# A change to a kernel

A Trainium2 kernel in raw Bass. Each change is traced through the code before it is run; then its result is given, and at the end why.

## The inputs

From the reference program:

~~~python
kernel_name = 'mk_adj_preln_d2_adj_r2_9ce8bd'
~~~

The reference program's inputs, by name, type and shape:

~~~text
x: float32 [2048, 512]
adj: float32 [2048, 2048]
L1_gnn_adj_scaling_factor: float32 []
L1_gnn_weight: float32 [512, 512]
L1_gnn_wgt_alpha: float32 []
L1_gnn_act_alpha: float32 []
L1_gnn_act_alpha2: float32 []
~~~

## The kernel

This version passes the check below. Lines that stand in the diff are not repeated here, as marked.

~~~python
from contextlib import ExitStack
import concourse.bass as bass
from concourse import mybir
ALU = mybir.AluOpType
ACT = mybir.ActivationFunctionType
AX_X = mybir.AxisListType.X
F32 = mybir.dt.float32
F32R = mybir.dt.float32r
BF16 = mybir.dt.bfloat16
P = 128
GROUP = 4
RING = 2
STAGE = 4
LN_EPS = 1e-5
ACT_LEVELS = 15.0
WGT_LEVELS = 7.0
ROUND = 12582912.0
FREE = 1
TINY = 2.0 ** -100
def chain_plans(starts):
    plans = {"act": {}, "dve": {}, "pe": {}}
    for j, s in enumerate(starts):
        for eng, parts in (("dve", ((s, 0), (s + 1, 1), (s + 2, 2), (s + 6, 3))),
                           ("act", ((s, 0), (s + 1, 1), (s + 4, 2), (s + 6, 3))),
                           ("pe", ((s + 2, 2), (s + 4, 3)))):
            for k, part in parts:
                plans[eng].setdefault(k, []).append((j, part))
    return plans
def wait_for(eng, sem, value):
    if isinstance(value, int) and value <= 0:
        return
    eng.wait_ge(sem, value)
def gnn_layers_kernel(
    nc: bass.Bass,
    x: bass.AP,
    adj: bass.AP,
    weight: bass.AP,
    params: bass.AP,
    out: bass.AP,
):
    N, D = x.shape
    NB = N // P
    NG = NB // GROUP
    DC = D // P
    GC = GROUP * P
    STEPS = NG * NB
    assert N % (P * GROUP) == 0 and D == 512 and NB == NG * GROUP and DC == GROUP
    u_dram = nc.dram_tensor("u_scratch", [N, D], F32).ap()
    x1_dram = nc.dram_tensor("x1_scratch", [N, D], F32).ap()
    adj_rows = adj.rearrange("(k p) n -> p k n", p=P)
    x_rows = x.rearrange("(k p) d -> p k d", p=P)
    u_rows = u_dram.rearrange("(k p) d -> p k d", p=P)
    x1_rows = x1_dram.rearrange("(k p) d -> p k d", p=P)
    out_rows = out.rearrange("(k p) d -> p k d", p=P)
    w_rows = weight.rearrange("(c p) n -> p c n", p=P)
    plans = chain_plans([1, 4, 6, 9])
    last_plans = chain_plans([1, 3, 5, 7])
    LINKS_LAYERNORM = 6
    LINKS_CHAINS = 10 * GROUP
    with ExitStack() as ctx:
        def sb(name, shape, dt, where=ctx):
            return where.enter_context(nc.sbuf_tensor(name, shape, dt))
        def pb(name, shape, dt):
            return ctx.enter_context(nc.psum_tensor(name, shape, dt))
        def sem(name):
            return ctx.enter_context(nc.semaphore(name))
        adjT = sb("adjT", [P, NB, N], F32)
        with ExitStack() as left:
            vec = sb("vec", [P, NB, D], F32, left)
        sq_wide = sb("sq_wide", [P, NB, D], F32R)
        wq = sb("wq", [P, DC, D], BF16)
        ident16 = sb("ident16", [P, P], BF16)
        par = sb("par", [P, 4], F32)
        ipar = sb("ipar", [P, 4], F32)
        delta = sb("delta", [P, 4], F32)
        kappa = sb("kappa", [P, 1], F32)
        dinv = sb("dinv", [P, NB], F32)
        stats = sb("stats", [P, GROUP, 6], F32)
        mv = sb("mv", [P, GROUP, 2], F32)
        var_ = sb("var_", [P, NB], F32)
        root = sb("root", [P, NB], F32)
# ... lines 82 to 113 stand in the diff
        a_loaded = [sem(f"a_loaded{i}") for i in range(STAGE)]
        ident_made = sem("ident_made")
        ident_zeroed = sem("ident_zeroed")
        ones_made = sem("ones_made")
        a_rowsummed = sem("a_rowsummed")
        bank_filled = [sem(f"bank_filled{i}") for i in range(GROUP)]
        bank_drained = [sem(f"bank_drained{i}") for i in range(GROUP)]
        w_stat = sem("w_stat")
        w_total = sem("w_total")
        w_mean = sem("w_mean")
        var_made = sem("var_made")
# ... lines 125 to 130 stand in the diff
        b_loaded = [sem(f"b_loaded{i}") for i in range(STAGE)]
        b_formed = sem("b_formed")
        hi_made = sem("hi_made")
        lo_made = sem("lo_made")
        vhi_made = sem("vhi_made")
        vlo_made = sem("vlo_made")
        steps_done = sem("steps_done")
        acc_ready = sem("acc_ready")
        acc_drained = sem("acc_drained")
        u_made = sem("u_made")
        u_stored = sem("u_stored")
        u_loaded = [sem(f"u_loaded{i}") for i in range(NG)]
        xr_loaded = [sem(f"xr_loaded{i}") for i in range(GROUP)]
        x1_stored = [sem(f"x1_stored{i}") for i in range(GROUP)]
        x1_loaded = [sem(f"x1_loaded{i}") for i in range(GROUP)]
        out_stored = [sem(f"out_stored{i}") for i in range(GROUP)]
        h2_made = sem("h2_made")
        h2q_made = sem("h2q_made")
        h2qT_ready = sem("h2qT_ready")
# ... lines 150 to 168 stand in the diff
                    wait_for(sp, a_rowsummed, piece - STAGE + 1)
# ... lines 170 to 181 stand in the diff
                    wait_for(sp, lo_made, step(0, q, k) - STAGE + 1)
                    sp.dma_start(b_stage[:, k % STAGE, :],
                                 adj_rows[:, k, bass.ds(q * GC, GC)]).then_inc(b_loaded[k % STAGE], 16)
                    if k == 7 and not (isinstance(q, int) and q == 0):
                        store_u(q - 1)
            def store_u(q):
                sp.wait_ge(u_made, GROUP * (q + 1))
                sp.dma_start(u_rows[:, bass.ds(q * GROUP, GROUP), :], rows[:, :, :]).then_inc(u_stored, 16)
            load_b(0)
            with sp.Fori(1, NG) as q:
                load_b(q)
            for g in range(NG - 1):
                sp.wait_ge(vlo_made, step(0, NG - 1, GROUP * (g + 1)))
                sp.wait_ge(vhi_made, step(0, NG - 1, GROUP * (g + 1)))
                if g == 0:
                    sp.wait_ge(u_stored, 16 * (FREE + NG - 1))
                sp.dma_start(vec[:, g * GROUP:(g + 1) * GROUP, :],
                             u_rows[:, g * GROUP:(g + 1) * GROUP, :]).then_inc(u_loaded[g], 16)
            store_u(NG - 1)
            sp.wait_ge(u_stored, 16 * (FREE + NG))
            sp.wait_ge(vlo_made, STEPS)
            sp.wait_ge(vhi_made, STEPS)
            sp.dma_start(vec[:, NB - GROUP:NB, :], u_rows[:, NB - GROUP:NB, :]).then_inc(u_loaded[NG - 1], 16)
            for j in range(GROUP):
                sp.dma_start(rows[:, j, :], x_rows[:, j, :]).then_inc(xr_loaded[j], 16)
            def store_x1(q):
                for j in range(GROUP):
                    sp.wait_ge(acc_drained, GROUP * (NG + q) + j + 1)
                    sp.dma_start(x1_rows[:, bass.ds(q * GROUP + j, 1), :], rows[:, j:j + 1, :]
                                 ).then_inc(x1_stored[j], 16)
            with sp.Fori(1, NG) as q:
                store_x1(q - 1)
                for j in range(GROUP):
                    sp.wait_ge(sq_made, GROUP * (q - 1) + j + 1)
                    sp.dma_start(rows[:, j:j + 1, :], x_rows[:, bass.ds(q * GROUP + j, 1), :]
                                 ).then_inc(xr_loaded[j], 16)
            store_x1(NG - 1)
            for j in range(GROUP):
                sp.wait_ge(sq_made, GROUP * (NG - 1) + j + 1)
                sp.wait_ge(x1_stored[j], 16 * NG)
                sp.dma_start(rows[:, j, :], x1_rows[:, j, :]).then_inc(x1_loaded[j], 16)
            def store_out(q):
                for j in range(GROUP):
                    sp.wait_ge(acc_drained, GROUP * (2 * NG + q) + j + 1)
                    sp.dma_start(out_rows[:, bass.ds(q * GROUP + j, 1), :], rows[:, j:j + 1, :]
                                 ).then_inc(out_stored[j], 16)
            with sp.Fori(1, NG) as q:
                store_out(q - 1)
                for j in range(GROUP):
                    sp.wait_ge(out_stored[j], 16 * q)
                    sp.dma_start(rows[:, j:j + 1, :], x1_rows[:, bass.ds(q * GROUP + j, 1), :]
                                 ).then_inc(x1_loaded[j], 16)
            store_out(NG - 1)
            for j in range(GROUP):
                sp.wait_ge(out_stored[j], 16 * NG)
        @block.gpsimd
        def _(pool):
            nc.gpsimd.memset(ident32[:, :], 0.0).then_inc(ident_zeroed, 1)
            nc.gpsimd.memset(ident16[:, :], 0.0).then_inc(ident_zeroed, 1)
            nc.gpsimd.memset(ones[:, :], 1.0).then_inc(ones_made, 1)
            pool.wait_ge(ident_zeroed, 2)
            for m in (ident32, ident16):
                nc.gpsimd.affine_select(out=m[:, :], in_=m[:, :], compare_op=ALU.not_equal, fill=1.0,
                                        base=0, pattern=[[-1, P]], channel_multiplier=1
                                        ).then_inc(ident_made, 1)
            def split_low(phase, q):
                for k in range(NB):
                    n = step(phase, q, k)
                    pool.wait_ge(vhi_made, n + 1)
                    wait_for(pool, steps_done, n - RING + 1)
                    nc.gpsimd.tensor_tensor(vlo[:, k % RING, :], vec[:, k, :], vhi32[:, k % RING, :],
                                            ALU.subtract).then_inc(vlo_made, 1)
            for phase in range(2):
                split_low(phase, 0)
# ... lines 256 to 262 stand in the diff
        def _(act):
# ... lines 264 to 317 stand in the diff
                    nc.scalar.activation(rows[:, j, :], rows[:, j, :], ACT.Relu, bias=nbias[:, 0:1],
                                         scale=rs[:, 0:1]).then_inc(h2_made, 1)
                elif part == 2:
                    act.wait_ge(h2qT_ready, i + FREE + 1)
                    act.wait_ge(sup_ready, i + FREE)
                    nc.scalar.activation(h2qT[:, :, :], t16[:, 0:D].rearrange("p (c r) -> p c r", c=DC),
                                         ACT.Copy).then_inc(h2qT_made, 1)
                else:
                    act.wait_ge(sup_ready, i + FREE + 1)
                    nc.scalar.activation(rows[:, j, :], sup[:, :], ACT.Relu, scale=delta[:, 2:3]
# ... lines 328 to 334 stand in the diff
            with act.Fori(1, NG) as q:
                group(0, q, {})
            group(1, 0, {})
            with act.Fori(1, NG) as q:
                group(1, q, plans["act"], q - 1)
            group(2, 0, last_plans["act"], NG - 1)
            with act.Fori(1, NG) as q:
                group(2, q, {})
        @block.vector
        def _(dve):
            links = [0, 0]
            rounds = [0]
            def link(ins):
                links[1] += 1
                ins.then_inc(link_sem, 1)
                dve.wait_ge(link_sem, rounds[0] + links[0] + links[1])
            def links_close(times, per=None):
                assert per is None or links[1] == per, links
                links[0] += links[1] * times
                links[1] = 0
                rounds[0] = 0
            def rsqrt(width, requests):
                v, y, a = var_[:, 0:width], rs[:, 0:width], newton[:, 0:width]
                dve.wait_ge(root_made, requests)
                link(nc.vector.reciprocal(y, root[:, 0:width]))
                link(nc.vector.tensor_tensor(a, y, v, ALU.mult))
                link(nc.vector.tensor_tensor(a, a, y, ALU.mult))
                link(nc.vector.tensor_scalar(a, a, -0.5, 1.5, ALU.mult, ALU.add))
                link(nc.vector.tensor_tensor(y, y, a, ALU.mult))
            dve.wait_ge(params_loaded, 16)
            link(nc.vector.reciprocal(ipar[:, :], par[:, :]))
            link(nc.vector.tensor_scalar(delta[:, 0:1], par[:, 2:3], 1.0 / ACT_LEVELS, None, ALU.mult))
            link(nc.vector.tensor_scalar(delta[:, 1:2], par[:, 1:2], 1.0 / WGT_LEVELS, None, ALU.mult))
            link(nc.vector.tensor_tensor(delta[:, 2:3], delta[:, 0:1], delta[:, 1:2], ALU.mult))
# ... lines 369 to 419 stand in the diff
                phase0(rg)
            links_close(NG - 1, LINKS_LAYERNORM)
            for b in range(GROUP):
                dve.wait_ge(bank_drained[b], NG * NG)
            dve.wait_ge(a_rowsummed, NG * NG)
            link(nc.vector.tensor_reduce(out=rowsum[:, :], in_=rowpart[:, :, :].rearrange("p c b -> p b c"),
                                         op=ALU.add, axis=AX_X))
            link(nc.vector.tensor_reduce(out=colsum[:, :], in_=colpart[:, :].rearrange("p (c b) -> p b c", c=NG),
                                         op=ALU.add, axis=AX_X))
# ... lines 429 to 453 stand in the diff
                    dve.wait_ge(acc_ready, (GROUP - 1) * (phase * NG + q) + b + 1)
                else:
                    dve.wait_ge(steps_done, step(phase, q, NB))
            def drain(phase, q):
                for b in range(GROUP):
                    wait_bank(phase, q, b)
                    if phase == 0:
                        if b == 0:
                            dve.wait_ge(u_stored, 16 * (q + FREE))
                        nc.vector.scalar_tensor_tensor(
                            out=rows[:, b:b + 1, :], in0=acc[:, b:b + 1, :], scalar=0.5,
                            in1=vec[:, bass.ds(q * GROUP + b, 1), :],
                            op0=ALU.mult, op1=ALU.add).then_inc(acc_drained, 1)
                    elif phase == 1:
                        dve.wait_ge(xr_loaded[b], 16 * (q + 1))
                        nc.vector.tensor_tensor(rows[:, b, :], rows[:, b, :], acc[:, b, :], ALU.add
                                                ).then_inc(acc_drained, 1)
                    else:
                        dve.wait_ge(x1_loaded[b], 16 * (q + 1))
                        nc.vector.scalar_tensor_tensor(
                            out=rows[:, b, :], in0=acc[:, b, :], scalar=kappa[:, 0:1], in1=rows[:, b, :],
                            op0=ALU.mult, op1=ALU.add).then_inc(acc_drained, 1)
            def scale_u(q):
                for b in range(GROUP):
                    dve.wait_ge(acc_drained, GROUP * q + b + 1)
                    nc.vector.tensor_scalar(rows[:, b, :], rows[:, b, :], dinv[:, bass.ds(q * GROUP + b, 1)],
                                            None, ALU.mult).then_inc(u_made, 1)
            def quantise(tile, inverse, result):
                link(nc.vector.tensor_scalar(tile, tile, inverse, 1.0, ALU.mult, ALU.min))
                link(nc.vector.tensor_scalar(tile, tile, ACT_LEVELS, ROUND, ALU.mult, ALU.add))
                return nc.vector.tensor_scalar(result, tile, -ROUND, None, ALU.add)
            def chain(g, j, part):
                i = g * GROUP + j
                if part == 0:
                    dve.wait_ge(acc_drained, NG * GROUP + i + 1)
                    nc.vector.bn_stats(out=stats[:, 0, :], in_=rows[:, j, :])
                    dve.drain()
                    link(nc.vector.bn_aggr(out=mv[:, 0, :], in_=stats[:, 0, :]))
# ... lines 492 to 498 stand in the diff
                elif part == 2:
                    dve.wait_ge(h2_made, i + 1)
                    dve.wait_ge(h2qT_ready, i + FREE)
                    quantise(rows[:, j, :], ipar[:, 2:3], h2q[:, :]).then_inc(h2q_made, 1)
                else:
                    dve.wait_ge(sup_made, i + FREE + 1)
                    quantise(rows[:, j:j + 1, :], ipar[:, 3:4], sq[:, bass.ds(i, 1), :]
                             ).then_inc(sq_made, 1)
            def group(phase, q, drained, plan, g=None):
                if not isinstance(q, int):
                    rounds[0] = (q - 1) * LINKS_CHAINS
                for k in range(0, NB, 2):
                    if phase == 0:
                        form_b(q, k)
                        form_b(q, k + 1)
                    split_low(phase, q, k)
                    if k == 0 and drained:
                        drain(*drained)
# ... lines 517 to 527 stand in the diff
            links_close(1, 0)
            with dve.Fori(1, NG) as q:
                group(1, q, (1, q - 1), plans["dve"], q - 1)
            links_close(NG - 1, LINKS_CHAINS)
            group(2, 0, (1, NG - 1), last_plans["dve"], NG - 1)
            links_close(1, LINKS_CHAINS)
            with dve.Fori(1, NG) as q:
                group(2, q, (2, q - 1), {})
            drain(2, NG - 1)
        @block.tensor
        def _(pe):
# ... lines 539 to 550 stand in the diff
                    pe.wait_ge(a_loaded[cg], 16 * (rg + 1))
                    for kk in range(GROUP):
                        wait_for(pe, bank_drained[kk], piece)
                        for r in range(GROUP):
                            ins = nc.tensor.transpose(bank[kk][:, r * P:(r + 1) * P],
                                                      a_stage[:, cg, r, kk * P:(kk + 1) * P], ident32[:, :])
                        ins.then_inc(bank_filled[kk], 1)
            phase0(0)
            with pe.Fori(1, NG) as rg:
# ... lines 560 to 584 stand in the diff
                    elif last:
                        ins.then_inc(acc_ready, 1)
            def chain(i, part):
                if part == 2:
                    pe.wait_ge(h2q_made, i + 1)
                    pe.wait_ge(h2qT_made, i + FREE)
                    for c in range(DC):
                        ins = nc.tensor.transpose(t16[:, c * P:(c + 1) * P], h2q[:, c * P:(c + 1) * P],
                                                  ident16[:, :])
                    ins.then_inc(h2qT_ready, 1)
                elif part == 3:
                    pe.wait_ge(h2qT_made, i + FREE + 1)
                    pe.wait_ge(sup_made, i + FREE)
                    for c in range(DC):
                        ins = nc.tensor.matmul(sup[:, :], h2qT[:, c, :], wq[:, c, :],
                                               start=c == 0, stop=c == DC - 1)
                    ins.then_inc(sup_ready, 1)
# ... lines 602 to 613 stand in the diff
            group(2, 0, last_plans["pe"], NG - 1)
            with pe.Fori(1, NG) as q:
                group(2, q, {})
_OUTS = [((2048, 512), "float32")]
def kernel(**inputs):
    import numpy as _np
    import concourse.bacc as _bacc
    from concourse import mybir as _mybir
    from concourse.bass_utils import run_bass_kernel_spmd as _run
    def scalar(name):
        return _np.asarray(inputs[name]).reshape(1, 1)
    params = _np.ascontiguousarray(_np.broadcast_to(_np.concatenate(
        [scalar("L1_gnn_adj_scaling_factor"), scalar("L1_gnn_wgt_alpha"), scalar("L1_gnn_act_alpha"),
         scalar("L1_gnn_act_alpha2")], axis=1), (P, 4)))
    given = {"x": inputs["x"], "adj": inputs["adj"], "weight": inputs["L1_gnn_weight"], "params": params}
    nc = _bacc.Bacc("TRN2", target_bir_lowering=False, num_devices=1)
    arrays, args = {}, []
    for name, a in given.items():
        a = _np.ascontiguousarray(a)
        arrays[f"in_{name}_dram"] = a
        args.append(nc.dram_tensor(f"in_{name}_dram", a.shape, _mybir.dt.from_np(a.dtype), kind="ExternalInput").ap())
    for i, (shape, dtype) in enumerate(_OUTS):
        dt = _mybir.dt.from_np(_np.dtype(dtype))
        args.append(nc.dram_tensor(f"out_{i}_dram", shape, dt, kind="ExternalOutput").ap())
    gnn_layers_kernel(nc, *args)
    r = _run(nc, [arrays], core_ids=[0])
    return r.results[0]["out_0_dram"]
~~~

## The check

Each version is built for the chip and then run in the instruction-level simulator with its race detector on. The run must end, and the outputs must be finite and agree with the reference within bounds. A version can fail by a data race, a semaphore race, a deadlock, NaN or inf, wrong values, a read of memory that it has not written, or a refusal by the build. The simulator fills memory that was never written with NaN and refuses most reads of bytes that still belong to an earlier tile.

## Change 1, to the kernel above

~~~diff
--- before.py
+++ after.py
@@ -82,32 +82,41 @@
         rs = sb("rs", [P, NB], F32)
         newton = sb("newton", [P, NB], F32)
         nbias = sb("nbias", [P, GROUP], F32)
+        ones = sb("ones", [P, P], F32)
+        wst = sb("wst", [P, 2 * DC + 2], F32)
+        rowpart = sb("rowpart", [P, NG, NB], F32)
+        colpart = sb("colpart", [P, NG * NB], F32)
+        rowsum = sb("rowsum", [P, NB], F32)
+        colsum = sb("colsum", [P, NB], F32)
+        deg = sb("deg", [P, NB], F32)
         with ExitStack() as early:
             a_stage = sb("a_stage", [P, STAGE, GROUP, GC], F32, early)
-            w_sb = sb("w_sb", [P, DC, D], F32, early)
             ident32 = sb("ident32", [P, P], F32, early)
-            ones = sb("ones", [P, P], F32, early)
-            rowpart = sb("rowpart", [P, NG, NB], F32, early)
-            colpart = sb("colpart", [P, NG * NB], F32, early)
-            rowsum = sb("rowsum", [P, NB], F32, early)
-            colsum = sb("colsum", [P, NB], F32, early)
-            deg = sb("deg", [P, NB], F32, early)
-            wst = sb("wst", [P, 8], F32, early)
-        hi = sb("hi", [P, RING, GC], F32R)
-        lo = sb("lo", [P, RING, GC], F32R)
-        vhi = sb("vhi", [P, RING, D], F32R)
-        vlo = sb("vlo", [P, RING, D], F32R)
+        halves = sb("halves", [P, 4 * RING, D], F32R)
+        hi, lo, vhi, vlo = (halves[:, i * RING:(i + 1) * RING, :] for i in range(4))
+        hi_wide, lo_wide = (halves[:, i * 2 * RING:(i + 1) * 2 * RING, :] for i in range(2))
         rows = sb("rows", [P, GROUP, D], F32)
         h2q = sb("h2q", [P, D], BF16)
         h2qT = sb("h2qT", [P, DC, P], BF16)
         with ExitStack() as first:
             b_stage = sb("b_stage", [P, STAGE, GC], F32, first)
+            w_sb = sb("w_sb", [P, DC, D], F32, first)
         sq = sb("sq", [P, NB, D], BF16)
         acc = pb("acc", [P, GROUP, D], F32)
         bank = [pb(f"bank{i}", [P, GC], F32) for i in range(GROUP)]
         sup = bank[0]
         t16 = bank[1][:, :].bitcast(BF16)
-        hi32, vhi32 = hi[:].bitcast(F32), vhi[:].bitcast(F32)
+        vhi32 = vhi.bitcast(F32)
+        def step(phase, q, k):
+            return phase * STEPS + q * NB + k
+        def slots(phase, q, k):
+            n = step(phase, q, k)
+            if phase < 2:
+                return hi[:, k % RING, :], lo[:, k % RING, :], n - RING + 1
+            free = n - 2 * RING + 1
+            if isinstance(q, int):
+                free = max(free, min(n - RING + 1, 2 * STEPS))
+            return hi_wide[:, k % (2 * RING), :], lo_wide[:, k % (2 * RING), :], free
         params_loaded = sem("params_loaded")
         w_loaded = sem("w_loaded")
         x_loaded = sem("x_loaded")
@@ -125,6 +134,7 @@
         root_made = sem("root_made")
         norm_made = sem("norm_made")
         h_made = sem("h_made")
+        dinv_made = sem("dinv_made")
         g_made = sem("g_made")
         wq_made = sem("wq_made")
         link_sem = sem("link_sem")
@@ -150,19 +160,15 @@
         h2qT_made = sem("h2qT_made")
         sup_ready = sem("sup_ready")
         sup_made = sem("sup_made")
+        sq_widened_act = sem("sq_widened_act")
         sq_widened = sem("sq_widened")
         sq_made = sem("sq_made")
-        def step(phase, q, k):
-            return phase * STEPS + q * NB + k
+        root_degree, root_weights, root_block = NG + 1, NG + 2, NG + 3
         block = ctx.enter_context(nc.Block())
         @block.sync
         def _(sp):
             sp.sem_inc(u_stored, FREE * 16)
             def load_adj(rg):
-                if not isinstance(rg, int):
-                    sp.wait_ge(x_loaded, 16 * rg)
-                sp.dma_start(vec[:, bass.ds(rg * GROUP, GROUP), :],
-                             x_rows[:, bass.ds(rg * GROUP, GROUP), :]).then_inc(x_loaded, 16)
                 for cg in range(NG):
                     piece = rg * NG + cg
                     wait_for(sp, bank_filled[GROUP - 1], piece - STAGE + 1)
@@ -170,12 +176,16 @@
                     sp.dma_start(a_stage[:, cg, :, :],
                                  adj_rows[:, bass.ds(rg * GROUP, GROUP), cg * GC:(cg + 1) * GC]
                                  ).then_inc(a_loaded[cg], 16)
+                if not isinstance(rg, int):
+                    sp.wait_ge(x_loaded, 16 * rg)
+                sp.dma_start(vec[:, bass.ds(rg * GROUP, GROUP), :],
+                             x_rows[:, bass.ds(rg * GROUP, GROUP), :]).then_inc(x_loaded, 16)
             load_adj(0)
             with sp.Fori(1, NG) as rg:
                 load_adj(rg)
+            sp.dma_start(w_sb[:, :, :], w_rows).then_inc(w_loaded, 16)
             sp.wait_ge(bank_filled[GROUP - 1], NG * NG)
             sp.wait_ge(a_rowsummed, NG * NG)
-            sp.wait_ge(wq_made, 1)
             def load_b(q):
                 for k in range(NB):
                     wait_for(sp, hi_made, step(0, q, k) - STAGE + 1)
@@ -256,7 +266,7 @@
                 with pool.Fori(1, NG) as q:
                     split_low(phase, q)
             pool.wait_ge(vhi_made, 2 * STEPS)
-            for k in range(NB):
+            for k in range(NB // 2, NB):
                 pool.wait_ge(sq_made, k + 1)
                 nc.gpsimd.tensor_copy(sq_wide[:, k, :], sq[:, k, :]).then_inc(sq_widened, 1)
         @block.scalar
@@ -264,54 +274,71 @@
             act.sem_inc(h2qT_made, FREE)
             act.sem_inc(sup_made, FREE)
             act.dma_start(par[:, :], params[:, :]).then_inc(params_loaded, 16)
-            act.dma_start(w_sb[:, :, :], w_rows).then_inc(w_loaded, 16)
-            act.wait_ge(w_loaded, 16)
-            nc.scalar.activation(acc[:, :, :], w_sb[:, :, :], ACT.Copy, accum_out=wst[:, 0:1]
-                                 ).then_inc(w_stat, 1)
-            act.wait_ge(w_mean, 1)
-            nc.scalar.activation(acc[:, :, :], w_sb[:, :, :], ACT.Square, bias=wst[:, 2:3],
-                                 accum_out=wst[:, 1:2]).then_inc(w_stat, 1)
             def take_root(count, width):
                 act.wait_ge(var_made, count)
                 nc.scalar.activation(root[:, 0:width], var_[:, 0:width], ACT.Sqrt).then_inc(root_made, 1)
-            take_root(1, 1)
             def phase0(rg):
-                take_root(rg + 2, GROUP)
+                for cg in range(NG):
+                    for kk in range(GROUP):
+                        kb = cg * GROUP + kk
+                        act.wait_ge(bank_filled[kk], rg * NG + cg + 1)
+                        nc.scalar.activation(adjT[:, kb, bass.ds(rg * GC, GC)], bank[kk][:, :], ACT.Copy,
+                                             accum_out=colpart[:, bass.ds(rg * NB + kb, 1)]
+                                             ).then_inc(bank_drained[kk], 1)
+                take_root(rg + 1, GROUP)
                 act.wait_ge(norm_made, rg + 1)
                 for j in range(GROUP):
                     tile = vec[:, bass.ds(rg * GROUP + j, 1), :]
                     nc.scalar.activation(tile, tile, ACT.Relu, bias=nbias[:, j:j + 1],
                                          scale=rs[:, j:j + 1]).then_inc(h_made, 1)
-                for cg in range(NG):
-                    for kk in (0, 2):
-                        kb = cg * GROUP + kk
-                        act.wait_ge(bank_filled[kk], rg * NG + cg + 1)
-                        nc.scalar.activation(adjT[:, kb, bass.ds(rg * GC, GC)], bank[kk][:, :], ACT.Copy,
-                                             accum_out=colpart[:, bass.ds(rg * NB + kb, 1)]
-                                             ).then_inc(bank_drained[kk], 1)
             phase0(0)
             with act.Fori(1, NG) as rg:
                 phase0(rg)
-            take_root(NG + 2, NB)
+            take_root(root_degree, NB)
+            act.wait_ge(dinv_made, 1)
             def split_high(phase, q, k):
                 n = step(phase, q, k)
-                wait_for(act, steps_done, n - RING + 1)
+                hi_slot, _, free = slots(phase, q, k)
+                static = isinstance(q, int)
+                if phase == 0 and static:
+                    nc.scalar.activation(vec[:, k, :], vec[:, k, :], ACT.Copy, scale=dinv[:, k:k + 1]
+                                         ).then_inc(g_made, 1)
+                wait_for(act, steps_done, free)
+                if phase < 2:
+                    if phase == 0 and static:
+                        act.wait_ge(g_made, k + 1)
+                    if phase == 1 and static and k % GROUP == 0:
+                        act.wait_ge(u_loaded[k // GROUP], 16)
+                    nc.scalar.activation(vhi[:, k % RING, :], vec[:, k, :], ACT.Copy).then_inc(vhi_made, 1)
                 if phase == 0:
                     act.wait_ge(b_formed, n + 1)
                     piece = b_stage[:, k % STAGE, :]
                 else:
                     piece = adjT[:, k, bass.ds(q * GC, GC)]
-                nc.scalar.activation(hi[:, k % RING, :], piece, ACT.Copy).then_inc(hi_made, 1)
-                if phase < 2:
-                    if phase == 0 and isinstance(q, int):
-                        act.wait_ge(g_made, k + 1)
-                    if phase == 1 and isinstance(q, int) and k % GROUP == 0:
-                        act.wait_ge(u_loaded[k // GROUP], 16)
-                    nc.scalar.activation(vhi[:, k % RING, :], vec[:, k, :], ACT.Copy).then_inc(vhi_made, 1)
+                nc.scalar.activation(hi_slot, piece, ACT.Copy).then_inc(hi_made, 1)
+            def weight_sums(k):
+                if 2 <= k < 2 + DC:
+                    if k == 2:
+                        act.wait_ge(w_loaded, 16)
+                    nc.scalar.activation(bank[3][:, :], w_sb[:, k - 2, :], ACT.Copy,
+                                         accum_out=wst[:, k - 2:k - 1]).then_inc(w_stat, 1)
+                elif 8 <= k < 8 + DC:
+                    if k == 8:
+                        act.wait_ge(w_mean, 1)
+                    nc.scalar.activation(bank[3][:, :], w_sb[:, k - 8, :], ACT.Square,
+                                         bias=wst[:, 2 * DC:2 * DC + 1],
+                                         accum_out=wst[:, DC + k - 8:DC + k - 7]).then_inc(w_stat, 1)
+                elif k == 13:
+                    take_root(root_weights, 1)
+            def widen(k):
+                if k == 0:
+                    act.wait_ge(vlo_made, 2 * STEPS)
+                act.wait_ge(sq_made, k + 1)
+                nc.scalar.activation(sq_wide[:, k, :], sq[:, k, :], ACT.Copy).then_inc(sq_widened_act, 1)
             def chain(g, j, part):
                 i = g * GROUP + j
                 if part == 0:
-                    take_root(NG + 3 + i, 1)
+                    take_root(root_block + i, 1)
                 elif part == 1:
                     act.wait_ge(norm_made, NG + 1 + i)
                     act.wait_ge(x1_stored[j], 16 * (g + 1))
@@ -328,7 +355,11 @@
                                          ).then_inc(sup_made, 1)
             def group(phase, q, plan, g=None):
                 for k in range(NB):
+                    if phase == 2 and isinstance(q, int) and k < NB // 2:
+                        widen(k)
                     split_high(phase, q, k)
+                    if phase == 0 and isinstance(q, int):
+                        weight_sums(k)
                     for j, part in plan.get(k, ()):
                         chain(g, j, part)
             group(0, 0, {})
@@ -369,51 +400,30 @@
             link(nc.vector.tensor_scalar(delta[:, 3:4], par[:, 3:4], 1.0 / ACT_LEVELS, None, ALU.mult))
             link(nc.vector.tensor_tensor(kappa[:, :], par[:, 0:1], ipar[:, 0:1], ALU.mult))
             link(nc.vector.tensor_tensor(kappa[:, :], kappa[:, :], delta[:, 3:4], ALU.mult))
-            dve.wait_ge(w_total, 1)
-            nc.vector.tensor_scalar(wst[:, 2:3], bank[0][:, 0:1], -1.0 / (D * D), None, ALU.mult
-                                    ).then_inc(w_mean, 1)
-            dve.wait_ge(w_total, 2)
-            nc.vector.tensor_scalar(var_[:, 0:1], bank[0][:, 1:2], 1.0 / (D * D - 1), None, ALU.mult
-                                    ).then_inc(var_made, 1)
-            dve.wait_ge(var_made, 1)
-            rsqrt(1, 1)
-            wf = w_sb[:, :, :]
-            link(nc.vector.tensor_scalar(wf, wf, wst[:, 2:3], rs[:, 0:1], ALU.add, ALU.mult))
-            link(nc.vector.tensor_scalar(wf, wf, ipar[:, 1:2], 1.0, ALU.mult, ALU.min))
-            link(nc.vector.tensor_scalar(wf, wf, -1.0, WGT_LEVELS, ALU.max, ALU.mult))
-            nc.vector.tensor_scalar(wq[:, :, :], wf, ROUND, -ROUND, ALU.add, ALU.add).then_inc(wq_made, 1)
             links_close(1)
             def phase0(rg):
+                for cg in range(NG):
+                    dve.wait_ge(a_loaded[cg], 16 * (rg + 1))
+                    nc.vector.tensor_reduce(out=rowpart[:, cg, bass.ds(rg * GROUP, GROUP)],
+                                            in_=a_stage[:, cg, :, :], op=ALU.add, axis=AX_X
+                                            ).then_inc(a_rowsummed, 1)
                 dve.wait_ge(x_loaded, 16 * (rg + 1))
                 if not isinstance(rg, int):
                     rounds[0] = (rg - 1) * LINKS_LAYERNORM
                     dve.wait_ge(h_made, GROUP * rg)
                 for j in range(GROUP):
-                    ins = nc.vector.bn_stats(out=stats[:, j, :], in_=vec[:, bass.ds(rg * GROUP + j, 1), :]
-                                             .rearrange("p a d -> p (a d)"))
+                    nc.vector.bn_stats(out=stats[:, j, :], in_=vec[:, bass.ds(rg * GROUP + j, 1), :]
+                                       .rearrange("p a d -> p (a d)"))
                 dve.drain()
                 for j in range(GROUP):
                     ins = nc.vector.bn_aggr(out=mv[:, j, :], in_=stats[:, j, :])
                 link(ins)
                 nc.vector.tensor_scalar(var_[:, 0:GROUP], mv[:, :, 1], LN_EPS, None, ALU.add
                                         ).then_inc(var_made, 1)
-                rsqrt(GROUP, rg + 2)
+                rsqrt(GROUP, rg + 1)
                 nc.vector.scalar_tensor_tensor(out=nbias[:, :], in0=mv[:, :, 0], scalar=-1.0,
                                                in1=rs[:, 0:GROUP],
                                                op0=ALU.mult, op1=ALU.mult).then_inc(norm_made, 1)
-                for cg in range(NG):
-                    piece = rg * NG + cg
-                    dve.wait_ge(a_loaded[cg], 16 * (rg + 1))
-                    nc.vector.tensor_reduce(out=rowpart[:, cg, bass.ds(rg * GROUP, GROUP)],
-                                            in_=a_stage[:, cg, :, :], op=ALU.add, axis=AX_X
-                                            ).then_inc(a_rowsummed, 1)
-                    for kk in (1, 3):
-                        kb = cg * GROUP + kk
-                        dve.wait_ge(bank_filled[kk], piece + 1)
-                        nc.vector.tensor_scalar(adjT[:, kb, bass.ds(rg * GC, GC)], bank[kk][:, :], 1.0, None,
-                                                ALU.mult, ALU.add,
-                                                accum_out=colpart[:, bass.ds(rg * NB + kb, 1)]
-                                                ).then_inc(bank_drained[kk], 1)
             phase0(0)
             links_close(1, LINKS_LAYERNORM)
             with dve.Fori(1, NG) as rg:
@@ -429,25 +439,40 @@
             link(nc.vector.tensor_tensor(deg[:, :], rowsum[:, :], colsum[:, :], ALU.add))
             link(nc.vector.tensor_scalar(deg[:, :], deg[:, :], 0.5, 1.0, ALU.mult, ALU.add))
             nc.vector.tensor_scalar(var_[:, :], deg[:, :], TINY, None, ALU.max).then_inc(var_made, 1)
-            dve.wait_ge(var_made, NG + 2)
-            rsqrt(NB, NG + 2)
-            link(nc.vector.scalar_tensor_tensor(out=dinv[:, :], in0=deg[:, :], scalar=0.0, in1=rs[:, :],
-                                                op0=ALU.is_gt, op1=ALU.mult))
-            dve.wait_ge(h_made, NB)
-            for k in range(NB):
-                nc.vector.tensor_scalar(vec[:, k, :], vec[:, k, :], dinv[:, k:k + 1], None, ALU.mult
-                                        ).then_inc(g_made, 1)
+            rsqrt(NB, root_degree)
+            nc.vector.scalar_tensor_tensor(out=dinv[:, :], in0=deg[:, :], scalar=0.0, in1=rs[:, :],
+                                           op0=ALU.is_gt, op1=ALU.mult).then_inc(dinv_made, 1)
             links_close(1)
+            def weights(k):
+                mean, total, wf = wst[:, 2 * DC:2 * DC + 1], wst[:, 2 * DC + 1:2 * DC + 2], w_sb[:, :, :]
+                if k == 7:
+                    dve.wait_ge(w_total, 1)
+                    link(nc.vector.tensor_reduce(out=total, in_=bank[0][:, 0:DC], op=ALU.add, axis=AX_X))
+                    nc.vector.tensor_scalar(mean, total, -1.0 / (D * D), None, ALU.mult
+                                            ).then_inc(w_mean, 1)
+                elif k == 13:
+                    dve.wait_ge(w_total, 2)
+                    link(nc.vector.tensor_reduce(out=total, in_=bank[0][:, DC:2 * DC], op=ALU.add, axis=AX_X))
+                    nc.vector.tensor_scalar(var_[:, 0:1], total, 1.0 / (D * D - 1), None, ALU.mult
+                                            ).then_inc(var_made, 1)
+                elif k == 14:
+                    rsqrt(1, root_weights)
+                    link(nc.vector.tensor_scalar(wf, wf, mean, rs[:, 0:1], ALU.add, ALU.mult))
+                    link(nc.vector.tensor_scalar(wf, wf, ipar[:, 1:2], 1.0, ALU.mult, ALU.min))
+                elif k == 15:
+                    link(nc.vector.tensor_scalar(wf, wf, -1.0, WGT_LEVELS, ALU.max, ALU.mult))
+                    nc.vector.tensor_scalar(wq[:, :, :], wf, ROUND, -ROUND, ALU.add, ALU.add
+                                            ).then_inc(wq_made, 1)
             def form_b(q, k):
                 dve.wait_ge(b_loaded[k % STAGE], 16 * (q * (NB // STAGE) + k // STAGE + 1))
                 nc.vector.tensor_tensor(b_stage[:, k % STAGE, :], b_stage[:, k % STAGE, :],
                                         adjT[:, k, bass.ds(q * GC, GC)], ALU.add).then_inc(b_formed, 1)
             def split_low(phase, q, k):
-                n = step(phase, q, k)
+                hi_slot, lo_slot, free = slots(phase, q, k)
                 piece = b_stage[:, k % STAGE, :] if phase == 0 else adjT[:, k, bass.ds(q * GC, GC)]
-                dve.wait_ge(hi_made, n + 1)
-                wait_for(dve, steps_done, n - RING + 1)
-                nc.vector.tensor_tensor(lo[:, k % RING, :], piece, hi32[:, k % RING, :], ALU.subtract
+                dve.wait_ge(hi_made, step(phase, q, k) + 1)
+                wait_for(dve, steps_done, free)
+                nc.vector.tensor_tensor(lo_slot, piece, hi_slot.bitcast(F32), ALU.subtract
                                         ).then_inc(lo_made, 1)
             def wait_bank(phase, q, b):
                 if b < GROUP - 1:
@@ -492,7 +517,7 @@
                     nc.vector.tensor_scalar(var_[:, 0:1], mv[:, 0, 1:2], LN_EPS, None, ALU.add
                                             ).then_inc(var_made, 1)
                 elif part == 1:
-                    rsqrt(1, NG + 3 + i)
+                    rsqrt(1, root_block + i)
                     nc.vector.scalar_tensor_tensor(out=nbias[:, 0:1], in0=mv[:, 0, 0:1], scalar=-1.0,
                                                    in1=rs[:, 0:1], op0=ALU.mult, op1=ALU.mult
                                                    ).then_inc(norm_made, 1)
@@ -517,11 +542,15 @@
                     for j, part in plan.get(k, ()):
                         chain(g, j, part)
                     split_low(phase, q, k + 1)
+                    if phase == 0 and isinstance(q, int):
+                        weights(k)
+                        weights(k + 1)
                     if k == 0 and drained and drained[0] == 0:
                         scale_u(drained[1])
                     for j, part in plan.get(k + 1, ()):
                         chain(g, j, part)
             group(0, 0, None, {})
+            links_close(1)
             with dve.Fori(1, NG) as q:
                 group(0, q, (0, q - 1), {})
             group(1, 0, (0, NG - 1), {})
@@ -539,12 +568,7 @@
             pe.sem_inc(h2qT_ready, FREE)
             pe.sem_inc(sup_ready, FREE)
             pe.wait_ge(ones_made, 1)
-            for s in range(2):
-                pe.wait_ge(w_stat, s + 1)
-                nc.tensor.matmul(bank[0][:, s:s + 1], ones[:, :], wst[:, s:s + 1], start=True, stop=True
-                                 ).then_inc(w_total, 1)
             pe.wait_ge(ident_made, 2)
-            pe.wait_ge(var_made, 1)
             def phase0(rg):
                 for cg in range(NG):
                     piece = rg * NG + cg
@@ -560,25 +584,28 @@
                 phase0(rg)
             def mm_step(phase, q, k):
                 n = step(phase, q, k)
-                s = k % RING
+                hi_slot, lo_slot, _ = slots(phase, q, k)
                 pe.wait_ge(hi_made, n + 1)
                 if phase < 2:
                     pe.wait_ge(vhi_made, n + 1)
                     pe.wait_ge(vlo_made, n + 1)
-                    moving = vhi[:, s, :]
+                    moving = vhi[:, k % RING, :]
                 else:
                     if isinstance(q, int):
-                        pe.wait_ge(sq_widened, k + 1)
+                        if k < NB // 2:
+                            pe.wait_ge(sq_widened_act, k + 1)
+                        else:
+                            pe.wait_ge(sq_widened, k - NB // 2 + 1)
                     moving = sq_wide[:, k, :]
                 pe.wait_ge(lo_made, n + 1)
                 first, last = k == 0, k == NB - 1
                 for b in range(GROUP):
-                    hi_b, lo_b = hi[:, s, b * P:(b + 1) * P], lo[:, s, b * P:(b + 1) * P]
+                    hi_b, lo_b = hi_slot[:, b * P:(b + 1) * P], lo_slot[:, b * P:(b + 1) * P]
                     if first:
                         wait_for(pe, acc_drained, GROUP * (phase * NG + q - 1) + b + 1)
                     nc.tensor.matmul(acc[:, b, :], hi_b, moving, start=first, stop=False)
                     if phase < 2:
-                        nc.tensor.matmul(acc[:, b, :], hi_b, vlo[:, s, :], start=False, stop=False)
+                        nc.tensor.matmul(acc[:, b, :], hi_b, vlo[:, k % RING, :], start=False, stop=False)
                     ins = nc.tensor.matmul(acc[:, b, :], lo_b, moving, start=False, stop=last)
                     if b == GROUP - 1:
                         ins.then_inc(steps_done, 1)
@@ -602,12 +629,19 @@
             def group(phase, q, plan, g=None):
                 for k in range(NB):
                     mm_step(phase, q, k)
+                    if phase == 0 and isinstance(q, int) and k in (5, 11):
+                        total_weights(1 + k // 6)
                     for j, part in plan.get(k, ()):
                         chain(g * GROUP + j, part)
-            pe.wait_ge(wq_made, 1)
+            def total_weights(count):
+                cols = slice((count - 1) * DC, count * DC)
+                pe.wait_ge(w_stat, count * DC)
+                nc.tensor.matmul(bank[0][:, cols], ones[:, :], wst[:, cols], start=True, stop=True
+                                 ).then_inc(w_total, 1)
             group(0, 0, {})
             with pe.Fori(1, NG) as q:
                 group(0, q, {})
+            pe.wait_ge(wq_made, 1)
             group(1, 0, {})
             with pe.Fori(1, NG) as q:
                 group(1, q, plans["pe"], q - 1)
~~~

### Trace

1. Hunks, in order.
 - Buffers: `ones`, `wst` (now 10 columns), `rowpart`, `colpart`, `rowsum`, `colsum`, `deg` leave `early`. One `halves` holds hi, lo, vhi, vlo as slots 0-1, 2-3, 4-5, 6-7, and phase 2 views it as `hi_wide` 0-3 and `lo_wide` 4-7. `w_sb` moves after `b_stage`.
 - Semaphores: `dinv_made` and `sq_widened_act` are new; root counts are renumbered.
 - SP: x follows adj; the w DMA moves to SP; the `wq_made` wait goes.
 - Pool: widens k 8..15 only.
 - drains all four banks, scales vec by dinv, writes vhi before hi, sums weights into wst with bank[3] taking the elementwise output, widens k 0..7.
 - DVE: loses the start-up weight work, two bank drains and the g scaling; gains `weights(k)`.
 - PE: `total_weights` after steps 5 and 11; `wq_made` is awaited before phase 1.

2. Space, per partition, from declared sizes. adjT 131072, vec/sq_wide 32768, wq 4096, ident16 256: 168192. The small tensors par to nbias are 16+16+16+4+64+96+32+64+64+64+64+16 = 516, giving 168708. The moved ones are 512+40+256+256+64+64+64 = 1256, giving B = 169964. Above B: halves 16384, rows 8192, h2q 1024, h2qT 1024, then b_stage 8192 + w_sb 8192, or sq 16384: 43008. Peak is 212972. The Trainium skill's SBUF page gives about 208 KiB usable after the descriptor scratch; exactly 208 KiB is 212992. The declared bytes fit by 20. Rounding of each tensor to 32 bytes would add 92+24 = 116 and overflow by 96; rounding to 16 would land on 212992. The printed lines do not show the allocator's rounding, so this stays an open risk and not a finding.

3. Overlays. Relative to B: a_stage 0..32768, ident32 to 33280; b_stage 26624..34816; w_sb 34816..43008. Does the early w DMA hit live data? It starts beyond ident32, so no. b_stage slot 3 covers ident32, but `sp.wait_ge(bank_filled[GROUP - 1], NG * NG)` and the `a_rowsummed` wait precede `load_b`. Dropping SP's `wq_made` wait is sound because b_stage no longer covers w_sb. sq covers w_sb, but its first write is in phase 1, after PE's `wq_made` wait.

4. Phase 0. Trip rg=0 loads pieces 0..3 unblocked, then x. Piece 4 needs bank_filled[3] ≥ 1 and a_rowsummed ≥ 1. DVE sums rows before awaiting x, and ACT drains banks before any root, so neither blocks SP. At rg=3 the last piece is 15; every bank reaches 16 drains, all from ACT, matching `NG * NG`. var_made gives 1..4, then 5 = `root_degree`, 6 = `root_weights`, 7+i for blocks. Links are 1+5 = 6 = LINKS_LAYERNORM.

5. Is the last h (h_made 13..16) ordered before ACT scales vec, now that `dve.wait_ge(h_made, NB)` is gone? ACT issues those four Relus, then the degree Sqrt with `root_made`. DVE waits root_made 5, makes dinv, and ACT waits `dinv_made`. The skill calls ScalarE a strict FIFO, so the Sqrt executes behind the Relus and its completion round trip stands between write and read. The same path protects rs before the degree `rsqrt` overwrites it. ACT's g write is followed by `act.wait_ge(g_made, k + 1)` before vhi reads it.
 First ACT writes to halves follow `dinv_made`, which follows all row sums and drains, so a_stage is dead.

6. Weight work, q=0. ACT k=2..5 writes wst 0..3, w_stat 4. PE after step 5 multiplies into bank[0] columns 0..3. DVE at pair (6,7) reaches `weights(7)` after lo 7; lo 7 needs hi 8 and steps_done 6, both obtainable without it. w_mean then lets ACT k=8..11 write wst 4..7. PE after step 11 needs w_stat 8, which only needs ACT's k=11. DVE `weights(13)` follows split_low(13), hence hi_made 14, then var_made 6; ACT waits for it after issuing that hi. ACT k=14 needs b_formed 15, which DVE makes after `weights(13)`. No cycle. `weights(14)` needs root_made 6, already requested at k=13.
 Bank safety: the second bank[0] matmul follows w_stat 8, hence w_mean, hence the first DVE read. Its start clears bits, not data. bank[3] has only ACT writes then; acc occupies the other four banks, eight in all. Mean and variance use D*D and D*D−1 as before.

7. Phase 1 begins with vhi before hi, so does `u_loaded[0]` hang hi_made 65? SP's g=0 load needs vlo/vhi 52 and u_stored 64, from stores 0..2 made in phase 0. It does not need drain(0, 3). u_loaded[3] needs that drain; ACT waits for it only at k=12, while DVE drains after hi 65. `links_close(1)` after the weights leaves group(1,0) with zero links, matching `links_close(1, 0)`.

8. Wide ring, phase 2. k=0, n=128: free = max(125, min(127,128)) = 127; slots 0 and 4 belonged to step 126, finished. k=1: 128. k=2: 128, slots 2 and 6. k=3: 128. k=4: 129, slot 0 after step 128. Trip q=3, k=15: n=191, free=188, so step 187, the same slot, is done. Old vhi readers on Pool end before steps_done since PE awaits vlo_made. ACT, DVE and PE use the same `slots`.

9. Widening over vec. ACT's `act.wait_ge(vlo_made, 2 * STEPS)` is 128; Pool's vlo needs vhi, so both readers are finished. DVE's last vec read precedes sq_made on its queue. ACT k=0..7 needs blocks 0..7, made by group(1,1) and group(1,2). PE waits `sq_widened_act` k+1 below 8 and `sq_widened` 1..8 above, matching Pool's loop. Blocks 12..15 arrive at DVE k=7, 9, 11, 13, ahead of PE steps 12..15; split_low(13) needs only steps_done 138. No hang.

10. New operands: a bf16 to F32R copy on ACT, one PSUM input per DVE reduce, and a per-partition scale on Copy. The skill's ScalarE page allows scale as a `[128,1]` pointer operand.

11. Weighing: ordering and values close throughout. The riskiest new access is ACT's write through `hi_wide` onto the old hi and lo slots, closed by `free = max(free, min(n - RING + 1, 2 * STEPS))`. The remaining doubt is the 20-byte margin, where allocator rounding or reserved constants would turn the outcome into a build refusal. On declared sizes the kernel fits, so a pass is forecast with that reservation.

Verdict before the run: it passes the check (chance of passing: 60 in 100).

### Result

The version was refused by the build.

~~~text
AssertionError: ran out of SBUF while allocating tensor w_sb (dt.float32[128, 4, 512]); need 8192B, have 7936B (base=221408, top=229344)
  line 672, in kernel: gnn_layers_kernel(nc, *args)
  line 103, in gnn_layers_kernel: w_sb = sb("w_sb", [P, DC, D], F32, first)
  line 62, in sb: return where.enter_context(nc.sbuf_tensor(name, shape, dt))
~~~

## Trying a fix

The build stops at `w_sb`: 8192 bytes are needed and 229344 - 221408 = 7936 remain, so 256 are missing. The base stands 16628 bytes above the 204780 that step 2's declared sizes give; 16384 of those match the descriptor scratch. Step 2 left rounding as a risk, not a finding. The change sets this off by moving seven tensors, 1256 bytes as declared, out of `early`, so they lie below `w_sb` for good; `rowpart`, `colpart`, `rowsum`, `colsum` and `deg` are 704 of these bytes. `sq`, 16384 bytes from base 213216, would miss the same 256. A repair must lower that shared base. Those five are dead once `dinv_made` rises, so they can share bytes with `halves`. They must precede `a_stage`: behind `ident32` they would fall under slot 3 of `b_stage`, whose load awaits no reduction.

~~~diff
--- before.py
+++ after.py
@@ -85,10 +85,10 @@
         ones = sb("ones", [P, P], F32)
         wst = sb("wst", [P, 2 * DC + 2], F32)
-        rowpart = sb("rowpart", [P, NG, NB], F32)
-        colpart = sb("colpart", [P, NG * NB], F32)
-        rowsum = sb("rowsum", [P, NB], F32)
-        colsum = sb("colsum", [P, NB], F32)
-        deg = sb("deg", [P, NB], F32)
         with ExitStack() as early:
+            rowpart = sb("rowpart", [P, NG, NB], F32, early)
+            colpart = sb("colpart", [P, NG * NB], F32, early)
+            rowsum = sb("rowsum", [P, NB], F32, early)
+            colsum = sb("colsum", [P, NB], F32, early)
+            deg = sb("deg", [P, NB], F32, early)
             a_stage = sb("a_stage", [P, STAGE, GROUP, GC], F32, early)
             ident32 = sb("ident32", [P, P], F32, early)
~~~

The base of `w_sb` falls to 220704, so `w_sb` and `sq` both end at 228896, 448 below the top. The five tensors lie in the first slot of `hi`, first written by ACT after `dinv_made`. `ident32` ends 33984 above `halves`' start, below `w_sb` at 34816, so the early w DMA stays clear, and `b_stage` loads still follow the last transposes and row sums. What remains is a second fault never simulated, such as ACT's successive writes to `bank[3]`. Chance of passing: 84 in 100.

The patched version passed the check.

The pass confirms that the lowered layout fits and that the five tensors share bytes with `halves` without a race in the simulator; it was not run on a chip. This cures the fault, adds no wait, and gives up only the permanent place of those five. "whose load awaits no reduction" is false: `sp.wait_ge(a_rowsummed, NG * NG)` precedes it. What it does not await is the later reduces that read `rowpart` and `colpart`.

## Why change 1 failed

The rule is that permanent tensors and the tallest overlay together must fit between the base and the top, each tensor padded. Before the change the seven tensors lay in `early`, on bytes that `sq` covered anyway, and likely 1024 B were spare. Moved out they cost 1256 B declared, 1280 B if padded to 32 bytes, while the overlay above them still takes 43008 B.

On a chip. The build refuses this version, so no program exists and nothing reaches a chip.

The trace in hindsight. Step 2 summed the declared bytes correctly, 212972, but treated "about 208 KiB usable" as an exact 212992 and left padding open, although it had found that 32-byte rounding "would add 92+24 = 116 and overflow by 96". Step 11 then forecast a pass "On declared sizes". The message puts the top 32 B under 224 KiB, and its base implies likely 128 B more reserved below, so the space is about 212832 B. Even unpadded, the sum would then exceed it by 140 B.

The passing kernel declared 211716 B, so its passing proved nothing for 1256 B more. A 20-byte margin against an approximate limit, with 4-, 16- and 40-byte tensors present, called for refusal as the forecast. The failing version never ran, but the patched version did, with the same instructions, and its pass agrees with the trace's verdict on ordering and values.

To carry over. When tensors move out of one overlay into permanent SBUF while another overlay sets the peak, add their padded bytes to the previous high-water mark. Treat a margin of a few bytes against the approximate 208 KiB as a likely refusal, since small tensors pad and some bytes are reserved.
